# A change to a kernel

A Trainium2 kernel in raw Bass. Each change is traced through the code before it is run; then its result is given, and at the end why.

## The inputs

From the reference program:

~~~python
kernel_name = 'mk_gnn_preln_d2_gnn_r32_62fa8a'
~~~

The reference program's inputs, by name, type and shape:

~~~text
x: float32 [1250, 128]
src: int32 [20000]
dst: int32 [20000]
edge_attr_4: float32 [20000, 4]
L0_gnn_W: float32 [128, 128]
L0_gnn_b_W: float32 [128]
L0_gnn_a_src: float32 [128]
L0_gnn_a_dst: float32 [128]
L0_gnn_a_b: float32 [1]
L0_gnn_res_W: float32 [128, 128]
L0_gnn_res_b: float32 [128]
L0_gnn_Wi: float32 [384, 128]
L0_gnn_Wh_g: float32 [384, 128]
L0_gnn_bi: float32 [384]
L0_gnn_bh: float32 [384]
L1_gnn_W_edge: float32 [4, 128, 128]
L1_gnn_b_edge: float32 [4, 128]
L1_gnn_W_ih: float32 [384, 128]
L1_gnn_W_hh: float32 [384, 128]
L1_gnn_b_ih: float32 [384]
L1_gnn_b_hh: float32 [384]
~~~

## The kernel

This version passes the check below. Parts that the changes do not touch are left out, as marked.

~~~python
from contextlib import ExitStack
from collections import namedtuple
import numpy as np
import concourse.bass as bass
from concourse import mybir
ALU = mybir.AluOpType
ACT = mybir.ActivationFunctionType
AX = mybir.AxisListType
F32 = mybir.dt.float32
F16 = mybir.dt.float16
BF16 = mybir.dt.bfloat16
F8 = mybir.dt.float8e4
I32 = mybir.dt.int32
U16 = mybir.dt.uint16
P = 128
N = 1250
E = 20000
TYPES = 4
STEPS = 4
NT = -(-N // P)
NP = NT * P
LAST = N - (NT - 1) * P
ET = -(-E // P)
EFULL = E // P
EREST = E - EFULL * P
GROUP = 6
LANE_PARTS = 3
SIXTH = 10923
WIN = 64
NW = NP // WIN
ETP = -(-ET // GROUP) * GROUP
assert all((n * SIXTH) >> 16 == n // GROUP for n in range(2 * P))
SLOTS = NW * ETP
CELLS = NT * WIN
HALF = CELLS // 2
# ... lines 36 to 38 left out
SPLIT = 4096.0
# ... lines 40 to 43 left out
EPS = 1e-5
# ... lines 45 to 47 left out
W_GAT, W_RES, W_GI, W_GH, W_EDGE, W_IH, W_HH, NWT = 0, 1, 2, 5, 8, 12, 15, 18
B_W, A_SRC, A_DST, B_RES, B_GI, B_GH, B_IH, B_HH, B_EDGE, NB = 0, 1, 2, 3, 4, 7, 10, 13, 16, 20
def build(nc, x, src, dst, attr, W, b_W, a_src, a_dst, a_b, res_W, res_b, Wi, Wh_g, bi, bh,
          W_edge, b_edge, W_ih, W_hh, b_ih, b_hh, out):
    with ExitStack() as ctx:
        def sb(name, shape, dt):
            return ctx.enter_context(nc.sbuf_tensor(name, shape, dt))
# ... lines 55 to 60 left out
        ident = sb("ident", [P, P], F32)
        diff = sb("diff", [P, P], F32)
        ones = sb("ones", [P, P], F32)
        iota = sb("iota", [P, CELLS], F16)
        iota_w = sb("iota_w", [P, NW], F32)
        base_w = sb("base_w", [P, NW], F32)
        row_up = sb("row_up", [P, 2], F32)
# ... lines 68 to 74 stand in the diff
        a_rows = sb("a_rows", [P, P], F32)
        far = sb("far", [P, 1], F32)
        store = sb("store", [P, ETP * P], BF16)
        used = [0]
        def carve(shape, dt, size):
            lo, n = used[0], size * int(np.prod(shape))
# ... lines 81 to 92 left out
        best = carve([2, P], F32, 4)
# ... lines 94 to 110 left out
        win_hi = sb("win_hi", [P, 2], F32)
        below = sb("below", [P, 2, NW], F32)
        above = sb("above", [P, 2, NW], F32)
# ... lines 114 to 122 stand in the diff
        packed = sb("packed", [P, NT * P], U16)
        wide = sb("wide", [P, NT * P + (TYPES + 1) * ETP], F32)
        pair_sum = sb("pair_sum", [P, NT * P], U16)
# ... lines 126 to 132 left out
        deg = sb("deg", [TYPES, NP], F32)
        absent = sb("absent", [P, NT * P], F32)
        masked = absent
        s_rows = sb("s_rows", [P, NT * P], F32)
# ... lines 137 to 143 left out
        denom_r = sb("denom_r", [P, 1], F32)
        s_dst = sb("s_dst", [P, NT], F32)
        ab_col = sb("ab_col", [P, 1], F32)
# ... lines 147 to 157 stand in the diff
        rstd = sb("rstd", [P, NT], F32)
        nmr = sb("nmr", [P, NT], F32)
        count32 = wide[:, 0:NT * P]
# ... lines 161 to 169 left out
        wn = sb("wn", [P, NWT, P], F32)
        wT = sb("wT", [P, NWT, P], F32)
        brow = sb("brow", [NB, P], F32)
        bcol = sb("bcol", [P, NB], F32)
        gb = sb("gb", [P, 2, 4], F32)
        bedge = sb("bedge", [TYPES, P], F32)
        outn = wn[:, 0:NT]
        big = ps("big", [P, 4, 512])
        small = ps("small", [P, 4, 512])
        psA, psB, psC, psD = (small[:, q] for q in range(4))
        smallf = small[:].rearrange("p b c -> p (b c)")
        bigf = big[:].rearrange("p b c -> p (b c)")
        L = sems("ld_", "attr src dst x w0 w1 w2 w3 w4 w5 w6 bias ab bedge out")
# ... lines 183 to 189 stand in the diff
        T = sems("t_", "ps hi lo init init_lo")
        X = sems("x_", "ps sum stats hT_ps hT")
        F = sems("f_", "ps out")
        V = sems("v_", "total total_ps verdict general")
        Z = sems("z_", "weights cells slot pair window counts sums kept biased zero nodes nodes_sb taken")
        block = ctx.enter_context(nc.Block())
        def fwin(f):
            return f.rearrange("p (i d) -> p i d", i=NT)
        def there(n):
# ... lines 199 to 208 stand in the diff
            return (n * 2 + half) * ETP + k * GROUP + u
        def cell_banks(layer, q):
            if layer == 1:
                return psC, psD
            return ((big[:, 2], big[:, 3]), (psB, psC))[q]
# ... lines 214 to 220 stand in the diff
            sp.wait_ge(C.pads, 4)
            for v, t, s in ((dst, dst_r, L.dst), (src, src_r, L.src)):
                sp.dma_start(t[:, 0], v[0:P * P].rearrange("(k e) -> k e", e=P)).then_inc(s, 16)
# ... lines 224 to 226 left out
            sp.dma_start(attr_r[:, 0], attr[0:P * P].rearrange("(k e) t -> k e t", e=P)).then_inc(L.attr, 16)
            sp.dma_start(attr_r[0:rest, 1], attr[P * P:EFULL * P].rearrange("(k e) t -> k e t", e=P)
                         ).then_inc(L.attr, 16)
            sp.dma_start(attr_r[rest:rest + 1, 1, 0:EREST],
                         attr[EFULL * P:E].rearrange("(k e) t -> k e t", k=1)).then_inc(L.attr, 16)
            sp.dma_start(xn[:, 0:NT - 1], x[0:(NT - 1) * P].rearrange("(i p) d -> p i d", p=P)).then_inc(L.x, 16)
            sp.dma_start(xn[0:LAST, NT - 1], x[(NT - 1) * P:N]).then_inc(L.x, 16)
            for c in range(NCH):
# ... lines 235 to 238 left out
                else:
                    sp.dma_start(out[c * CH:c * CH + P], outn[:, 2 * c]).then_inc(L.out, 16)
                    sp.dma_start(out[c * CH + P:N], outn[0:LAST, 2 * c + 1]).then_inc(L.out, 16)
            sp.wait_ge(L.out, 16 * (NCH + 1))
        @block.gpsimd
        def _(pool):
            g = nc.gpsimd
            g.memset(dst_r, PAD_DST).then_inc(C.pads, 1)
            g.memset(src_r[:, 1], 0).then_inc(C.pads, 1)
            g.memset(attr_r[:, 1], 0.0).then_inc(C.pads, 1)
            g.memset(xn[:, NT - 1], 0.0).then_inc(C.pads, 1)
            kw = dict(allow_small_or_imprecise_dtypes=True)
            g.iota(diff[:], pattern=[[1, P]], base=0, channel_multiplier=-1, **kw).then_inc(C.iota, 1)
            g.iota(iota_w[:], pattern=[[1, NW]], base=0, channel_multiplier=0, **kw).then_inc(C.iota, 1)
            g.iota(base_w[:], pattern=[[CELLS, NW]], base=0, channel_multiplier=0, **kw).then_inc(C.iota, 1)
# ... lines 254 to 262 stand in the diff
            g.memset(Wh[:, :, P:P + 1], 1.0).then_inc(C.const, 1)
            g.memset(pick[:], 0.0).then_inc(C.pool0, 1)
# ... lines 265 to 284 stand in the diff
                    last = g.tensor_tensor(cell_w[:, half], fields[:, 2],
                                           base_w[:, bass.ds(2 * J + half, 1)].to_broadcast([P, ETP]), ALU.subtract)
                last.then_inc(Z.cells, 1)
# ... lines 288 to 299 left out
        def _(act):
# ... lines 301 to 318 left out
            def layernorm_relu(r, tiles=range(NT)):
                act.wait_ge(S0.norm, r + 1)
                for i in tiles:
                    last = a.activation(hn[:, i], xn[:, i], ACT.Relu, bias=nmr[:, i:i + 1],
                                        scale=rstd[:, i:i + 1])
# ... lines 324 to 347 left out
            def exponentials(n):
                act.wait_ge(K.shift, n + 1)
                if later(n):
                    act.wait_ge(K.probT, n)
                a.activation(exp_a[:], masked[:], ACT.Exp, bias=shift_col[:, 0:1])
                a.activation(exp_b[:], masked[:], ACT.Exp, bias=shift_col[:, 1:2], scale=SLOPE).then_inc(K.exps, 1)
            def probs_out(n):
                act.wait_ge(K.probT, n + 1)
                if later(n):
                    act.wait_ge(K.agg, n)
                a.copy(probT[:], smallf[:, 0:NP]).then_inc(K.probsb, 1)
            def attn_out(n, J):
                act.wait_ge(K.recip, n + 1)
                a.activation(attn[:, bass.ds(J, 1)].rearrange("p a d -> p (a d)"), psD[:, 0:P], ACT.Copy,
# ... lines 362 to 368 stand in the diff
                if there(J - 3):
                    probs_out(J - 3)
                if there(J - 4):
                    attn_out(J - 4, J - 4)
                if there(J - 2):
                    exponentials(J - 2)
                if there(J):
                    evac(J, 0)
                if there(J - 1):
# ... lines 378 to 415 stand in the diff
                if not first:
                    act.wait_ge(G.ee, g - 1)
                a.activation(rz[:, q, 0], bank_rz[:, 0:CH], ACT.Tanh, bias=gb[:, layer, 0:1], scale=0.5)
                a.activation(rz[:, q, 1], bank_rz[:, CH:2 * CH], ACT.Tanh, bias=gb[:, layer, 1:2], scale=0.5)
                a.activation(hnb[:, q], bank_n[:, CH:2 * CH], ACT.Identity, bias=gb[:, layer, 3:4],
                             scale=0.5).then_inc(G.rz, 1)
# ... lines 422 to 426 left out
            def first_cells(after_first):
                cell_gates(0, 0, 0, True)
                after_first()
                for c in range(NCH):
                    if c + 1 < NCH:
                        cell_gates(0, c + 1, (c + 1) % 2, c == 0)
                    cell_new(c, c % 2, c < 2)
            def slow_counts(n):
                act.wait_ge(Z.window, 2 * n + 3)
                o = count32.rearrange("p (i d) -> p i d", i=NT)
                for half in range(2):
                    last = a.copy(o[:, :, half * WIN:(half + 1) * WIN].rearrange("p (b i) d -> p b i d", b=2),
                                  big[:, 2 * half:2 * half + 2, 0:HALF].rearrange("p b (i d) -> p b i d", d=WIN))
                last.then_inc(Z.counts, 1)
# ... lines 441 to 446 stand in the diff
                    slow_counts(J)
                    absences(NT + J)
                    counts_out(NT + J)
                    exponentials(NT + J)
                    probs_out(NT + J)
# ... lines 452 to 458 stand in the diff
                a.activation(h16[0][:, tiles, 0], hn[:, tiles], ACT.Copy, scale=SPLIT).then_inc(T.init, 1)
            act.wait_ge(X.hT_ps, 1)
            a.copy(hT[:], smallf[:, 0:NP]).then_inc(X.hT, 1)
            def b_out(s, c, parity):
# ... lines 463 to 465 left out
                a.activation(Bs[:, q].rearrange("p (q t) n -> p q (t n)", q=2), big[:, 2 * q:2 * q + 2],
                             ACT.Copy, scale=UNIT / SPLIT).then_inc(G.B_sb, 1)
            def split_hi(s, c, k, parity):
                act.wait_ge(T.ps, NCH * s + k + 1)
                a.activation(h16[parity][:, 2 * c:2 * c + 2, 0],
                             psB[:, 0:CH].rearrange("p (i d) -> p i d", d=P), ACT.Copy,
                             scale=SPLIT).then_inc(T.hi, 1)
# ... lines 473 to 507 left out
        def _(dve):
            v = nc.vector
            n = [0]
            def link(ins):
                n[0] += 1
                ins.then_inc(S0.chain, 1)
                dve.wait_ge(S0.chain, n[0])
# ... lines 515 to 529 left out
            v.tensor_tensor(ranks[:, :, 1], below[:], row_down[:].unsqueeze(2).to_broadcast([P, 2, NW]),
                            ALU.mult).then_inc(S0.ranks, 1)
            dve.wait_ge(L.src, 48)
            v.tensor_scalar(tmp_i[:, 2], src_r, 7, 6, ALU.logical_shift_right, ALU.logical_shift_left)
            link(v.tensor_scalar(tmp_i[:, 3], src_r, P - 1, None, ALU.bitwise_and))
# ... lines 535 to 540 stand in the diff
                last = v.tensor_tensor(notb[:, t], attr_r[:, :, :, t], best, ALU.is_lt)
            link(last)
            link(v.tensor_tensor(notb[:, 1], notb[:, 1], notb[:, 0], ALU.mult))
            link(v.tensor_tensor(notb[:, 2], notb[:, 2], notb[:, 1], ALU.mult))
            link(v.tensor_scalar(fields_r[:, 1], notb[:, 0], float(BASE - 1), 1.0, ALU.mult, ALU.add))
            link(v.scalar_tensor_tensor(fields_r[:, 1], notb[:, 1], float(BASE ** 2 - BASE), fields_r[:, 1],
# ... lines 547 to 566 stand in the diff
            link(last)
# ... lines 568 to 591 stand in the diff
                dve.sem_inc(K.taken, 1)
                with dve.Fori(0, tiles, GROUP) as k:
# ... lines 594 to 615 left out
            def row_max(n, J):
# ... lines 617 to 631 left out
                v.scalar_tensor_tensor(shift_col[:, 1:2], sd, SLOPE, lmax_col[:], ALU.mult,
                                       ALU.subtract).then_inc(K.shift, 1)
            def weigh(n):
                dve.wait_ge(K.exps, n + 1)
                v.tensor_tensor(exp_a[:], exp_a[:], exp_b[:], ALU.max).then_inc(K.larger, 1)
                dve.wait_ge(K.larger, n + 1)
                dve.wait_ge(K.counted, n + 1)
                v.tensor_tensor(exp_a[:], exp_a[:], count[:], ALU.mult).then_inc(K.probs, 1)
            def reciprocals(n):
                dve.wait_ge(K.agg, n + 1)
                v.tensor_scalar(denom[:], psD[:, P:P + 1], 1e-30, None, ALU.max).then_inc(K.denom, 1)
                dve.wait_ge(K.denom, n + 1)
# ... lines 644 to 668 stand in the diff
            v.tensor_reduce(total[:, 1:2], excess_sum[:], AX.X, ALU.add).then_inc(V.total, 1)
            dve.wait_ge(V.total_ps, 1)
            v.tensor_scalar(verdict[:, 0:1], big[0:1, 0, 0:1], float(E), None, ALU.not_equal)
# ... lines 672 to 678 stand in the diff
                    dve.wait_ge(G.vv, g)
                v.scalar_tensor_tensor(uu, rz[:, q, 0], 1.0, hnb[:, q], ALU.add, ALU.mult).then_inc(G.uu, 1)
# ... lines 681 to 683 left out
                v.scalar_tensor_tensor(vv[:, q], cell_banks(layer, q)[1][:, 0:CH], gb[:, layer, 2:3], uu,
                                       ALU.add, ALU.add).then_inc(G.vv, 1)
            def cell_back(c, g, q):
                dve.wait_ge(G.n, g + 1)
                cs = slice(c * CH, (c + 1) * CH)
                v.tensor_tensor(dd, hT[:, cs], nn[:, q], ALU.subtract).then_inc(G.dd, 1)
# ... lines 690 to 707 left out
            def first_cells(after_first):
                for c in range(NCH):
                    cell_front(0, c, c % 2, c < 2)
                    if c == 0:
                        after_first()
                    if c + 2 < NCH:
                        attention_in(c + 2)
                    if c > 0:
                        cell_back(c - 1, c - 1, (c - 1) % 2)
                    if c > 1:
                        layer_sum(c - 2)
                cell_back(NCH - 1, NCH - 1, (NCH - 1) % 2)
                layer_sum(NCH - 2)
                layer_sum(NCH - 1)
            def slow_hots(n, kind):
                dve.wait_ge(Z.cells, n + 1)
                dve.sem_inc(Z.taken, 1)
                for half in range(2):
                    with dve.Fori(0, ETP // GROUP) as k:
                        for u in range(GROUP):
                            dve.wait_ge(Z.slot, slow_edges(n, half, k, u) + 1)
# ... lines 729 to 731 left out
                            v.tensor_scalar(lane_slot[:, u], iota[:, 0:P],
                                            fields[:, 0, bass.ds(GROUP * k + u, 1)], None,
                                            ALU.is_equal).then_inc(Z.pair, 1)
# ... lines 735 to 742 stand in the diff
                v.memset(by_type[:, TYPES * ETP:], 1.0).then_inc(Z.weights, 1)
                dve.wait_ge(Z.weights, 1)
# ... lines 745 to 748 left out
                    reciprocals(NT + J)
                attention_in(0)
# ... lines 751 to 756 stand in the diff
            dve.wait_ge(X.stats, NCH)
# ... lines 758 to 763 stand in the diff
            for k, tiles in enumerate((slice(0, EARLY), slice(EARLY, NT))):
                dve.wait_ge(T.init, k + 1)
                v.scalar_tensor_tensor(h16[0][:, tiles, 1], hn[:, tiles], SPLIT, h16[0][:, tiles, 0], ALU.mult,
                                       ALU.subtract).then_inc(T.init_lo, 1)
            dve.wait_ge(X.hT, 1)
            dve.wait_ge(S0.bias2, 1)
            def split_lo(s, c, k, parity):
                dve.wait_ge(T.hi, NCH * s + k + 1)
                v.scalar_tensor_tensor(h16[parity][:, 2 * c:2 * c + 2, 1],
                                       psB[:, 0:CH].rearrange("p (i d) -> p i d", d=P), SPLIT,
                                       h16[parity][:, 2 * c:2 * c + 2, 0], ALU.mult,
                                       ALU.subtract).then_inc(T.lo, 1)
# ... lines 776 to 818 left out
            for c in range(NCH):
                dve.wait_ge(F.ps, c + 1)
                v.tensor_tensor(outn[:, 2 * c:2 * c + 2], xn[:, 2 * c:2 * c + 2],
                                (psB, psC)[c % 2][:, 0:CH].rearrange("p (i d) -> p i d", d=P),
                                ALU.add).then_inc(F.out, 1)
        @block.tensor
        def _(pe):
            t_ = nc.tensor
            mm = t_.matmul
            pe.wait_ge(C.ident, 1)
            pe.wait_ge(S0.ranks, 1)
            for b in range(2):
# ... lines 831 to 877 stand in the diff
                for b in range(2):
                    mm(big[:, 2 * half + b, 0:HALF], zero16[:, 0:P], zero16[:], start=True, stop=False,
                       skip_group_check=True)
                first, tiles, ahead = tiles_of
                with pe.Fori(0, tiles, GROUP) as k:
                    tile = nc.s_assert_within(first + k, 0, ETP - GROUP, skip_runtime_bounds_check_because=
                                              "first is a tile of edges, and the groups from it on end within ETP")
                    before = pe.snap(ahead + k)
                    for u in range(0, GROUP, 2):
                        pe.wait_ge(K.pair, before + u + 2)
                        for slot in (u, u + 1):
                            for b in range(2):
                                last = mm(big[:, 2 * half + b, 0:HALF],
                                          lane_hot[:, bass.ds(tile + slot, 1)].rearrange("p a l -> p (a l)"),
                                          cell_hot[:, slot, b * HALF:(b + 1) * HALF],
# ... lines 893 to 905 stand in the diff
                                  stop=(b == 1), skip_group_check=True)
                last.then_inc(K.countT, 1)
            def prob_turn(n, counted):
                pe.wait_ge(K.probs, n + 1)
                pe.wait_ge(K.absent, counted)
                pe.wait_ge(K.counted, counted)
                for i in range(NT):
                    last = t_.transpose(smallf[:, i * P:(i + 1) * P], exp_a[:, i * P:(i + 1) * P], ident[:])
                last.then_inc(K.probT, 1)
            def aggregate(n):
                pe.wait_ge(K.probsb, n + 1)
                if later(n):
                    pe.wait_ge(K.attn, n)
                for i in range(NT):
                    last = mm(psD[:, 0:P + 1], probT[:, i * P:(i + 1) * P], Wh[:, i], start=(i == 0),
# ... lines 921 to 978 stand in the diff
                bank_rz, bank_n = cell_banks(layer, q)
                r, z, nx, nh = bank_rz[:, 0:CH], bank_rz[:, CH:2 * CH], bank_n[:, 0:CH], bank_n[:, CH:2 * CH]
# ... lines 981 to 991 left out
            def residual(c):
# ... lines 993 to 995 left out
                mm(big[:, c % 2, 0:CH], wT[:, W_RES], hT[:, c * CH:(c + 1) * CH], start=True, stop=False,
                   skip_group_check=True)
                for i in range(2):
                    last = mm(big[:, c % 2, i * P:(i + 1) * P], attn[:, 2 * c + i], ident[:], start=False, stop=(i == 1),
                              skip_group_check=True)
                last.then_inc(G.a_ps, 1)
            def nodes_turn(c):
                pe.wait_ge(G.h, c + 1)
                if c >= 2:
                    pe.wait_ge(X.sum, c - 1)
                for i in range(2):
# ... lines 1007 to 1027 stand in the diff
                    for b in range(2):
                        mm(big[:, 2 * half + b, 0:HALF], zero16[:, 0:P], zero16[:], start=True, stop=False,
                           skip_group_check=True)
                    with pe.Fori(0, ETP // GROUP) as k:
                        for u in range(GROUP):
                            pe.wait_ge(Z.pair, slow_edges(n, half, k, u) + 1)
# ... lines 1034 to 1041 left out
                    last.then_inc(Z.window, 1)
            def slow_count_turn(n, J):
                pe.wait_ge(Z.counts, J + 2)
                pe.wait_ge(K.probsb, n)
                for i in range(NT):
                    last = t_.transpose(smallf[:, i * P:(i + 1) * P], count32[:, i * P:(i + 1) * P], ident[:])
                last.then_inc(K.countT, 1)
# ... lines 1049 to 1057 stand in the diff
                pe.sem_inc(Z.biased, 1)
                with pe.Fori(0, NT) as J:
                    slow_window(J)
                    slow_count_turn(NT + J, J)
# ... lines 1062 to 1072 stand in the diff
            for lo, hi in spans():
                last = mm(bigf[:, lo:hi], bedge[:], deg[:, lo:hi], start=True, stop=True)
            last.then_inc(S0.bias2_ps, 1)
            pe.wait_ge(X.sum, NCH)
# ... lines 1077 to 1080 left out
            last.then_inc(X.hT_ps, 1)
            pe.wait_ge(S0.bias2, 1)
# ... lines 1083 to 1210 left out
~~~

## The check

Each version is built for the chip and then run in the instruction-level simulator with its race detector on. The run must end, and the outputs must be finite and agree with the reference within bounds. A version can fail by a data race, a semaphore race, a deadlock, NaN or inf, wrong values, a read of memory that it has not written, or a refusal by the build. The simulator fills memory that was never written with NaN and refuses most reads of bytes that still belong to an earlier tile.

## Change 1, to the kernel above

~~~diff
--- before.py
+++ after.py
@@ -68,7 +68,6 @@
         row_down = sb("row_down", [P, 2], F32)
         zero16 = sb("zero16", [P, HALF], BF16)
         pick = sb("pick", [P, TYPES, TYPES], F16)
-        eps = sb("eps", [P, NT], F32)
         power = sb("power", [P, NT], F32)
         few = sb("few", [P, 1], F32)
         ident16 = sb("ident16", [P, P], F16)
@@ -114,9 +113,8 @@
         ranks = sb("ranks", [P, 2, 2, NW], F32)
         best40 = sb("best40", [2 * NW, 1], F32)
         rg_i = sb("rg_i", [1, 2, NW], I32)
-        rg_f = sb("rg_f", [1, 3, NW], F32)
-        one_row = sb("one_row", [1, NW], F32)
-        table = sb("table", [1, 3, NW], I32)
+        rg_f = sb("rg_f", [1, 2, NW], F32)
+        table = sb("table", [1, NW], I32)
         fields = sb("fields", [P, 3, ETP], F32)
         cell_w = sb("cell_w", [P, 2, ETP], F32)
         cell_hot = sb("cell_hot", [P, GROUP, CELLS], BF16)
@@ -147,11 +145,14 @@
         xn = sb("xn", [P, NT, P], F32)
         hn = sb("hn", [P, NT, P], F32)
         hT = sb("hT", [P, NP], F32)
-        WhT = sb("WhT", [P, NP], F32)
+        probT = sb("probT", [P, NP], F32)
+        w_gat = sb("w_gat", [P, P + 1], F32)
+        b_cols = sb("b_cols", [P, P], F32)
+        proj = sb("proj", [P, 4], F32)
+        dst_bias = sb("dst_bias", [P, 1], F32)
         Wh = sb("Wh", [P, NT, P + 1], F32)
         attn = sb("attn", [P, NT, P], F32)
-        probT = WhT
-        biasT = WhT
+        biasT = probT
         stats = sb("stats", [P, NT, 6], F32)
         mv = sb("mv", [P, NT, 2], F32)
         var_e = sb("var_e", [P, NT], F32)
@@ -183,7 +184,7 @@
         C = sems("c_", "iota pads const ident ident16 pool0 free")
         S0 = sems("s0_", "chain rows ranks ranks_T best best_T table fields_T fields "
                   "w_T w_sb bias_sb hn stats var rstd norm lanes "
-                  "h_T h_sb WhT_ps WhT Wh_T Wh a_rows s_ps s_rows s_dst bias2_ps bias2")
+                  "h_T h_sb b_cols proj_ps proj folded Wh_ps Wh s_ps s_rows s_dst bias2_ps bias2")
         K = sems("k_", "cellw taken pair slot window evac digits conv countT absent counted excess rowmax logit "
                  "lmax shift exps larger probs probT probsb agg denom recip attn deg degsb")
         G = sems("g_", "B_ps B_sb a_ps aS gates rz uu vv n dd ee h turn")
@@ -199,10 +200,10 @@
             return not isinstance(n, int) or 0 <= n < NT
         def later(n, k=1):
             return not isinstance(n, int) or n >= k
-        def edge_tiles(eng, j):
-            return (eng.value_load(table[0:1, 0, j:j + 1]),
-                    eng.value_load(table[0:1, 1, j:j + 1]),
-                    eng.value_load(table[0:1, 2, j:j + 1], min_val=0, max_val=SLOTS))
+        def edge_tiles(eng, j, ahead):
+            word = eng.value_load(table[0:1, j:j + 1], min_val=0, max_val=256 * (ETP + 1))
+            first, tiles = eng.snap(word & 255), eng.snap(word >> 8)
+            return (first, tiles, ahead), eng.snap(ahead + tiles)
         def slow_tile(s, J, t):
             return NT + (s * NT + J) * TYPES + t
         def slow_edges(n, half, k, u):
@@ -214,7 +215,7 @@
         def nodes_bank(c):
             return (psA, psD)[c % 2][:, 0:CH]
         def degree_bank(n):
-            return big[0:TYPES, 2 + n // 4 % 2]
+            return big[0:TYPES, (2, 1, 0)[(n + 2) // 4]]
         @block.sync
         def _(sp):
             rest = EFULL - P
@@ -254,9 +255,7 @@
             g.iota(row_up[:], pattern=[[P, 2]], base=1, channel_multiplier=1, **kw).then_inc(C.iota, 1)
             g.iota(row_down[:], pattern=[[-P, 2]], base=2 * P, channel_multiplier=-1, **kw).then_inc(C.iota, 1)
             g.iota(iota[:], pattern=[[1, CELLS]], base=0, channel_multiplier=0, **kw).then_inc(C.iota, 1)
-            g.memset(one_row[:], 1.0).then_inc(C.const, 1)
             g.memset(zero16[:], 0.0).then_inc(C.const, 1)
-            g.memset(eps[:], EPS).then_inc(C.const, 1)
             g.memset(power[:], -0.5).then_inc(C.const, 1)
             g.memset(few[:], 1.0 - BASE).then_inc(C.const, 1)
             g.memset(ones[:], 1.0).then_inc(C.const, 1)
@@ -265,20 +264,10 @@
             pool.wait_ge(C.pool0, 1)
             for t in range(TYPES):
                 g.memset(pick[:, t, t:t + 1], UNIT).then_inc(C.const, 1)
-            def window_cells(j, half):
-                if later(j, 2):
-                    pool.wait_ge(K.window, j - 1)
-                g.tensor_tensor(cell_w[:, half], fields[:, 2],
-                                base_w[:, bass.ds(j, 1)].to_broadcast([P, ETP]), ALU.subtract).then_inc(K.cellw, 1)
             def norm_scale(r):
-                pool.wait_ge(S0.stats, r + 1)
-                g.tensor_tensor(var_e[:], mv[:, :, 1], eps[:], ALU.add).then_inc(S0.var, 1)
                 pool.wait_ge(S0.var, r + 1)
                 g.tensor_tensor(rstd[:], var_e[:], power[:], ALU.pow).then_inc(S0.rstd, 1)
             norm_scale(0)
-            pool.wait_ge(S0.fields, 2)
-            for j in range(NW):
-                window_cells(j, j % 2)
             def slow_cells(n, J):
                 pool.wait_ge(Z.window, 2 * n + 1)
                 for half in range(2):
@@ -362,7 +351,7 @@
                              scale=denom_r[:, 0:1]).then_inc(K.attn, 1)
             def degrees(lo, hi):
                 act.wait_ge(K.deg, hi)
-                a.copy(deg[:, lo * P:hi * P], degree_bank(lo)[:, 0:(hi - lo) * P]).then_inc(K.degsb, 1)
+                a.copy(deg[:, lo * P:hi * P], degree_bank(lo)[:, (lo + 2) % 4 * P:(lo + 2) % 4 * P + (hi - lo) * P]).then_inc(K.degsb, 1)
             def turn(J):
                 if there(J - 1):
                     evac(J - 1, 1)
@@ -378,38 +367,40 @@
                     absences(J - 1)
                     counts_out(J - 1, count_sum[:, J - 1:J])
                     excesses(J - 1)
-            def weights(k):
+            act.wait_ge(S0.w_T, 1)
+            a.copy(w_gat[:, 0:P], psA[:, 0:P])
+            a.copy(wT[:, W_RES], psA[:, P:2 * P]).then_inc(S0.w_sb, 1)
+            a.copy(bcol[:], psA[:, 2 * P:2 * P + NB]).then_inc(S0.bias_sb, 1)
+            act.wait_ge(C.const, 5 + TYPES)
+            act.wait_ge(S0.bias_sb, 1)
+            a.activation(b_cols[:], ones[:], ACT.Copy, scale=bcol[:, B_W:B_W + 1]).then_inc(S0.b_cols, 1)
+            act.wait_ge(S0.proj_ps, 1)
+            a.copy(proj[:], psA[:, 0:4]).then_inc(S0.proj, 1)
+            act.wait_ge(S0.proj, 1)
+            act.wait_ge(L.ab, 16)
+            a.copy(w_gat[:, P:P + 1], proj[:, 1:2])
+            a.activation(dst_bias[:], proj[:, 3:4], ACT.Identity, bias=ab_col[:, 0:1])
+            a.activation(a_rows[:], ones[:], ACT.Copy, scale=proj[:, 0:1]).then_inc(S0.folded, 1)
+            for k in range(4):
                 act.wait_ge(S0.w_T, 2 + k)
-                a.copy(wT[:, 2 + 4 * k:6 + 4 * k], big[:, k % 2].rearrange("p (m o) -> p m o", o=P)
-                       ).then_inc(S0.w_sb, 1)
-            act.wait_ge(S0.w_T, 1)
-            a.copy(wT[:, 0:2], psD[:, 0:2 * P].rearrange("p (m o) -> p m o", o=P)).then_inc(S0.w_sb, 1)
-            a.copy(bcol[:], psD[:, 2 * P:2 * P + NB]).then_inc(S0.bias_sb, 1)
+                a.copy(wT[:, 2 + 4 * k:6 + 4 * k], big[:, k].rearrange("p (m o) -> p m o", o=P)).then_inc(S0.w_sb, 1)
             layernorm_relu(0)
             act.wait_ge(S0.h_T, 1)
             a.copy(hT[:], smallf[:, 0:NP]).then_inc(S0.h_sb, 1)
-            act.wait_ge(S0.WhT_ps, 1)
-            act.wait_ge(S0.bias_sb, 1)
-            a.activation(WhT[:], smallf[:, 0:NP], ACT.Identity, bias=bcol[:, B_W:B_W + 1]).then_inc(S0.WhT, 1)
-            act.wait_ge(C.const, 7 + TYPES)
-            a.activation(a_rows[:], ones[:], ACT.Copy, scale=bcol[:, A_SRC:A_SRC + 1]).then_inc(S0.a_rows, 1)
+            act.wait_ge(S0.Wh_ps, 1)
+            act.wait_ge(S0.folded, 1)
+            tiles3 = small[:, 0:3, 0:3 * (P + 1)].rearrange("p b (i o) -> p b i o", o=P + 1)
+            a.copy(Wh[:, 0:9, 0:P].rearrange("p (b i) o -> p b i o", b=3), tiles3[:, :, :, 0:P])
+            a.copy(Wh[:, 9, 0:P], psD[:, 0:P]).then_inc(S0.Wh, 1)
+            a.activation(s_dst[:, 0:9].rearrange("p (b i) -> p b i", b=3), tiles3[:, :, :, P], ACT.Identity,
+                         bias=dst_bias[:, 0:1])
+            a.activation(s_dst[:, 9:10], psD[:, P:P + 1], ACT.Identity, bias=dst_bias[:, 0:1]).then_inc(S0.s_dst, 1)
+            turn(0)
             act.wait_ge(S0.s_ps, 1)
-            act.wait_ge(L.ab, 16)
-            a.copy(s_rows[:], smallf[:, 0:NP]).then_inc(S0.s_rows, 1)
-            a.activation(s_dst[:], psD[:, 0:NT], ACT.Identity, bias=ab_col[:, 0:1]).then_inc(S0.s_dst, 1)
-            act.wait_ge(S0.Wh_T, 1)
-            a.copy(Wh[:, :, 0:P], smallf[:, 0:NP].rearrange("p (i o) -> p i o", o=P)).then_inc(S0.Wh, 1)
-            for J in range(NT + 1):
+            a.activation(s_rows[:], smallf[:, 0:NP], ACT.Identity, bias=proj[:, 2:3]).then_inc(S0.s_rows, 1)
+            for J in range(1, NT + 2):
                 turn(J)
-            weights(0)
-            weights(1)
-            degrees(0, 4)
-            turn(NT + 1)
-            weights(2)
-            weights(3)
-            degrees(4, 8)
-            turn(NT + 2)
-            degrees(8, 10)
+            degrees(0, 2)
             def cell_gates(layer, g, q, first=False):
                 bank_rz, bank_n = cell_banks(layer, q)
                 act.wait_ge(G.gates, g + 1)
@@ -441,6 +432,7 @@
             act.wait_ge(V.general, 1)
             flag = act.value_load(general[0:1, 0:1], min_val=0, max_val=1)
             with act.If(flag):
+                turn(NT + 2)
                 attn_out(NT - 1, NT - 1)
                 act.wait_ge(Z.weights, 1)
                 with act.Fori(0, NT) as J:
@@ -452,7 +444,10 @@
                     attn_out(NT + J, J)
                 first_cells(lambda: None)
             with act.If(1 - flag):
+                turn(NT + 2)
                 first_cells(lambda: attn_out(NT - 1, NT - 1))
+            degrees(2, 6)
+            degrees(6, 10)
             for k, tiles in enumerate((slice(0, EARLY), slice(EARLY, NT))):
                 layernorm_relu(1, range(tiles.start, tiles.stop))
                 act.wait_ge(S0.hn, 2 + k)
@@ -535,6 +530,8 @@
             v.tensor_copy(fields_r[:, 0], tmp_i[:, 3])
             link(v.tensor_tensor(tmp_i[:, 1], tmp_i[:, 1], tmp_i[:, 2], ALU.bitwise_or))
             v.scalar_tensor_tensor(fields_r[:, 2], win_r, float(CELLS), tmp_i[:, 1], ALU.mult, ALU.add)
+            dve.wait_ge(S0.ranks_T, 1)
+            v.tensor_reduce(best40[:], psA[0:2 * NW, 0:2 * P], AX.X, ALU.max).then_inc(S0.best, 1)
             dve.wait_ge(L.attr, 48)
             link(v.tensor_reduce(best, attr_r, AX.X, ALU.max))
             for t in range(3):
@@ -547,20 +544,6 @@
                                         ALU.mult, ALU.add))
             v.scalar_tensor_tensor(fields_r[:, 1], notb[:, 2], float(BASE ** 3 - BASE ** 2), fields_r[:, 1],
                                    ALU.mult, ALU.add).then_inc(S0.rows, 1)
-            dve.wait_ge(S0.ranks_T, 1)
-            v.tensor_reduce(best40[:], psA[0:2 * NW, 0:2 * P], AX.X, ALU.max).then_inc(S0.best, 1)
-            dve.wait_ge(S0.best_T, 1)
-            dve.wait_ge(C.const, 7 + TYPES)
-            up, down = psB[0:1, 0:NW], psB[0:1, NW:2 * NW]
-            link(v.tensor_scalar(rg_f[:, 1], down, -1.0, 2.0 * P, ALU.mult, ALU.add))
-            link(v.tensor_tensor(rg_f[:, 0], rg_f[:, 1], up, ALU.min))
-            link(v.tensor_tensor(rg_f[:, 1], up, rg_f[:, 0], ALU.subtract))
-            link(v.tensor_scalar(rg_i[:, 0], rg_f[:, 1], GROUP - 1.0, float(SIXTH), ALU.add, ALU.mult))
-            link(v.tensor_scalar(rg_i[:, 1], rg_i[:, 0], 16, None, ALU.logical_shift_right))
-            link(v.tensor_scalar(rg_f[:, 1], rg_i[:, 1], 1.0, float(GROUP), ALU.max, ALU.mult))
-            link(v.tensor_tensor_scan(rg_f[:, 2], one_row[:], rg_f[:, 1], 0.0, ALU.mult, ALU.add))
-            link(v.tensor_tensor(rg_f[:, 2], rg_f[:, 2], rg_f[:, 1], ALU.subtract))
-            v.tensor_copy(table[:], rg_f[:]).then_inc(S0.table, 1)
             dve.wait_ge(L.x, 32)
             for i in range(NT):
                 last = v.bn_stats(stats[:, i], xn[:, i])
@@ -568,24 +551,44 @@
             for i in range(NT):
                 last = v.bn_aggr(mv[:, i], stats[:, i])
             last.then_inc(S0.stats, 1)
+            def variances(r):
+                dve.wait_ge(S0.stats, r + 1)
+                v.tensor_scalar(var_e[:], mv[:, :, 1], EPS, None, ALU.add).then_inc(S0.var, 1)
             def layernorm(r):
                 dve.wait_ge(S0.rstd, r + 1)
                 v.scalar_tensor_tensor(nmr[:], mv[:, :, 0], -1.0, rstd[:], ALU.mult, ALU.mult).then_inc(S0.norm, 1)
+            def window_cells(j, half):
+                if j >= 2:
+                    dve.wait_ge(K.pair, ends[j - 2])
+                v.tensor_scalar(cell_w[:, half], fields[:, 2], -float(CELLS * j), None, ALU.add).then_inc(K.cellw, 1)
+            variances(0)
+            dve.wait_ge(S0.best_T, 1)
+            dve.wait_ge(C.const, 5 + TYPES)
+            up, down = psB[0:1, 0:NW], psB[0:1, NW:2 * NW]
+            link(v.tensor_scalar(rg_f[:, 1], down, -1.0, 2.0 * P, ALU.mult, ALU.add))
+            link(v.tensor_tensor(rg_f[:, 0], rg_f[:, 1], up, ALU.min))
+            link(v.tensor_tensor(rg_f[:, 1], up, rg_f[:, 0], ALU.subtract))
+            link(v.tensor_scalar(rg_i[:, 0], rg_f[:, 1], GROUP - 1.0, float(SIXTH), ALU.add, ALU.mult))
+            link(v.tensor_scalar(rg_i[:, 1], rg_i[:, 0], 16, None, ALU.logical_shift_right))
+            link(v.tensor_scalar(rg_f[:, 1], rg_i[:, 1], 1.0, 256.0 * GROUP, ALU.max, ALU.mult))
+            v.tensor_tensor(table[:], rg_f[:, 1], rg_f[:, 0], ALU.add).then_inc(S0.table, 1)
             dve.wait_ge(S0.fields, 2)
+            window_cells(0, 0)
+            window_cells(1, 1)
+            layernorm(0)
             part = ETP // LANE_PARTS
             for k in range(0, ETP, part):
                 v.tensor_tensor(lane_hot[:, k:k + part],
                                 iota[:, 0:P].unsqueeze(1).to_broadcast([P, part, P]),
                                 fields[:, 0, k:k + part].unsqueeze(2).to_broadcast([P, part, P]),
                                 ALU.is_equal).then_inc(S0.lanes, 1)
-                if k == 0:
-                    layernorm(0)
-            dve.wait_ge(S0.bias_sb, 1)
-            for l, (gi, gh) in enumerate(((B_GI, B_GH), (B_IH, B_HH))):
-                link(v.tensor_tensor(gb[:, l, 0:2], bcol[:, gi:gi + 2], bcol[:, gh:gh + 2], ALU.add))
-                v.tensor_scalar(gb[:, l, 0:2], gb[:, l, 0:2], 0.5, None, ALU.mult)
-                v.tensor_copy(gb[:, l, 2:3], bcol[:, gi + 2:gi + 3])
-                link(v.tensor_scalar(gb[:, l, 3:4], bcol[:, gh + 2:gh + 3], 0.5, None, ALU.mult))
+            def gate_biases():
+                dve.wait_ge(S0.bias_sb, 1)
+                for l, (gi, gh) in enumerate(((B_GI, B_GH), (B_IH, B_HH))):
+                    link(v.tensor_tensor(gb[:, l, 0:2], bcol[:, gi:gi + 2], bcol[:, gh:gh + 2], ALU.add))
+                    v.tensor_scalar(gb[:, l, 0:2], gb[:, l, 0:2], 0.5, None, ALU.mult)
+                    v.tensor_copy(gb[:, l, 2:3], bcol[:, gi + 2:gi + 3])
+                    link(v.tensor_scalar(gb[:, l, 3:4], bcol[:, gh + 2:gh + 3], 0.5, None, ALU.mult))
             def one_hots(j, half, tiles_of):
                 first, tiles, ahead = tiles_of
                 dve.wait_ge(K.cellw, j + 1)
@@ -644,25 +647,35 @@
                 if later(n):
                     dve.wait_ge(K.attn, n)
                 v.reciprocal(denom_r[:], denom[:]).then_inc(K.recip, 1)
+            def next_range(j):
+                if j < NW:
+                    ranges[j], ends[j] = edge_tiles(dve, j, ends[j - 1])
             def turn(J):
                 if there(J):
                     one_hots(2 * J, 0, ranges[2 * J])
                 if there(J - 1):
                     read_digits(J - 1)
-                for j in (2 * J + 1, 2 * J + 2):
-                    if j < NW:
-                        ranges[j] = edge_tiles(dve, j)
+                if there(J + 1):
+                    window_cells(2 * J + 2, 0)
                 if there(J - 2):
                     weigh(J - 2)
+                next_range(2 * J + 1)
+                next_range(2 * J + 2)
                 if there(J):
                     one_hots(2 * J + 1, 1, ranges[2 * J + 1])
                 if there(J - 1):
                     row_max(J - 1, J - 1)
+                if there(J + 1):
+                    window_cells(2 * J + 3, 1)
                 if there(J - 3):
                     reciprocals(J - 3)
-            ranges = {0: edge_tiles(dve, 0)}
+            dve.wait_ge(S0.table, 1)
+            ranges, ends = {}, {-1: 0}
+            next_range(0)
             for J in range(NT + 1):
                 turn(J)
+                if J == 0:
+                    gate_biases()
             dve.wait_ge(K.counted, NT)
             dve.wait_ge(K.excess, NT)
             v.tensor_reduce(total[:, 0:1], count_sum[:], AX.X, ALU.add)
@@ -672,7 +685,6 @@
             v.tensor_scalar(verdict[:, 1:2], big[0:1, 0, 1:2], 0.0, None, ALU.is_gt).then_inc(V.verdict, 1)
             dve.wait_ge(V.verdict, 1)
             v.tensor_tensor(general[:], verdict[:, 0:1], verdict[:, 1:2], ALU.max).then_inc(V.general, 1)
-            turn(NT + 1)
             def cell_front(layer, g, q, first=False):
                 dve.wait_ge(G.rz, g + 1)
                 if later(g):
@@ -735,8 +747,8 @@
             dve.wait_ge(V.general, 1)
             flag = dve.value_load(general[0:1, 0:1], min_val=0, max_val=1)
             with dve.If(flag):
+                turn(NT + 1)
                 turn(NT + 2)
-                dve.wait_ge(K.deg, NT)
                 for t in range(TYPES):
                     v.tensor_scalar(by_type[:, t * ETP:(t + 1) * ETP], fields[:, 1], float(BASE ** t), None,
                                     ALU.is_equal)
@@ -751,6 +763,7 @@
                 attention_in(1)
                 first_cells(lambda: None)
             with dve.If(1 - flag):
+                turn(NT + 1)
                 attention_in(0)
                 attention_in(1)
                 first_cells(lambda: turn(NT + 2))
@@ -758,6 +771,7 @@
             for i in range(NT):
                 last = v.bn_aggr(mv[:, i], stats[:, i])
             last.then_inc(S0.stats, 1)
+            variances(1)
             layernorm(1)
             dve.wait_ge(S0.bias2_ps, 1)
             v.tensor_copy(biasT[:], bigf[:, 0:NP]).then_inc(S0.bias2, 1)
@@ -831,47 +845,54 @@
                 last = t_.transpose(psA[0:2 * NW, b * P:(b + 1) * P],
                                     ranks[:, b].rearrange("p u w -> p (u w)"), ident[:])
             last.then_inc(S0.ranks_T, 1)
+            pe.wait_ge(S0.best, 1)
+            t_.transpose(psB[0:1, 0:2 * NW], best40[:], ident[0:2 * NW, 0:2 * NW]).then_inc(S0.best_T, 1)
             pe.wait_ge(S0.rows, 1)
             for f in range(3):
                 for b in range(2):
                     o = (psC, psC, psD)[f][:, (f % 2) * 2 * P + b * P:(f % 2) * 2 * P + (b + 1) * P]
                     last = t_.transpose(o, fields_r[:, f, b], ident[:])
             last.then_inc(S0.fields_T, 1)
-            pe.wait_ge(S0.best, 1)
-            t_.transpose(psB[0:1, 0:2 * NW], best40[:], ident[0:2 * NW, 0:2 * NW]).then_inc(S0.best_T, 1)
             def spans():
                 for lo in range(0, NP, 512):
                     yield lo, min(NP, lo + 512)
-            pe.wait_ge(S0.table, 1)
-            pe.wait_ge(S0.fields, 2)
             pe.wait_ge(L.bias, 16 * 9)
             pe.wait_ge(L.w0, 16)
             pe.wait_ge(L.w1, 16)
             for m in range(2):
-                t_.transpose(psD[:, m * P:(m + 1) * P], wn[:, m], ident[:])
-            t_.transpose(psD[:, 2 * P:2 * P + NB], brow[:], ident[0:NB, 0:NB]).then_inc(S0.w_T, 1)
+                t_.transpose(psA[:, m * P:(m + 1) * P], wn[:, m], ident[:])
+            t_.transpose(psA[:, 2 * P:2 * P + NB], brow[:], ident[0:NB, 0:NB]).then_inc(S0.w_T, 1)
+            for s in (L.w2, L.w3, L.w4, L.w5, L.w6):
+                pe.wait_ge(s, 16)
+            for k in range(4):
+                for m in range(4):
+                    last = t_.transpose(big[:, k, m * P:(m + 1) * P], wn[:, 2 + 4 * k + m], ident[:])
+                last.then_inc(S0.w_T, 1)
+            pe.wait_ge(S0.bias_sb, 1)
+            pe.wait_ge(S0.b_cols, 1)
+            mm(psA[:, 0:2], wn[:, W_GAT], bcol[:, A_SRC:A_DST + 1], start=True, stop=True, skip_group_check=True)
+            mm(psA[:, 2:4], b_cols[:], bcol[:, A_SRC:A_DST + 1], start=True, stop=True,
+               skip_group_check=True).then_inc(S0.proj_ps, 1)
+            pe.wait_ge(S0.table, 1)
+            pe.wait_ge(S0.fields, 2)
+            pe.wait_ge(S0.proj, 1)
             pe.wait_ge(S0.hn, 1)
             for i in range(NT):
                 last = t_.transpose(smallf[:, i * P:(i + 1) * P], hn[:, i], ident[:])
             last.then_inc(S0.h_T, 1)
             pe.wait_ge(S0.h_sb, 1)
-            pe.wait_ge(S0.w_sb, 1)
-            for lo, hi in spans():
-                last = mm(smallf[:, lo:hi], wT[:, W_GAT], hT[:, lo:hi], start=True, stop=True)
-            last.then_inc(S0.WhT_ps, 1)
-            pe.wait_ge(S0.WhT, 1)
-            pe.wait_ge(S0.bias_sb, 1)
+            pe.wait_ge(S0.folded, 1)
             for i in range(NT):
-                mm(psD[:, i:i + 1], WhT[:, i * P:(i + 1) * P], bcol[:, A_DST:A_DST + 1], start=True, stop=True,
-                   skip_group_check=True)
-            pe.wait_ge(S0.a_rows, 1)
-            for lo, hi in spans():
-                last = mm(smallf[:, lo:hi], a_rows[:], WhT[:, lo:hi], start=True, stop=True)
-            last.then_inc(S0.s_ps, 1)
-            pe.wait_ge(S0.s_rows, 1)
-            for i in range(NT):
-                last = t_.transpose(smallf[:, i * P:(i + 1) * P], WhT[:, i * P:(i + 1) * P], ident[:])
-            last.then_inc(S0.Wh_T, 1)
+                o = small[:, i // 3, i % 3 * (P + 1):(i % 3 + 1) * (P + 1)]
+                mm(o, hT[:, i * P:(i + 1) * P], w_gat[:], start=True, stop=False, skip_group_check=True)
+                last = mm(o[:, 0:P], ones[0:1, :], brow[B_W:B_W + 1], start=False, stop=True, skip_group_check=True)
+            last.then_inc(S0.Wh_ps, 1)
+            def score_rows():
+                pe.wait_ge(S0.Wh, 1)
+                pe.wait_ge(S0.s_dst, 1)
+                for lo, hi in spans():
+                    last = mm(smallf[:, lo:hi], a_rows[:], hT[:, lo:hi], start=True, stop=True)
+                last.then_inc(S0.s_ps, 1)
             def window(j, half, tiles_of):
                 if later(j, 2):
                     pe.wait_ge(K.evac, j - 1)
@@ -893,13 +914,15 @@
                                           start=False, stop=False, skip_group_check=True)
                         last.then_inc(K.slot, 2)
                 for b in range(2):
-                    last = mm(big[:, 2 * half + b, 0:HALF], zero16[:, 0:P], zero16[:], start=False, stop=True,
+                    last = mm(big[:, 2 * half + b, 0:2], zero16[:, 0:P], zero16[:, 0:2], start=False, stop=True,
                               skip_group_check=True)
                 last.then_inc(K.window, 1)
             def count_turn(n):
                 pe.wait_ge(K.conv, n + 1)
                 if n >= 2:
                     pe.wait_ge(K.probsb, n - 1)
+                else:
+                    pe.wait_ge(S0.s_rows, 1)
                 for i in range(NT):
                     for b in range(2):
                         last = mm(smallf[:, i * P:(i + 1) * P], pair_f8[:, i, :, b], ident16[:], start=(b == 0),
@@ -921,58 +944,44 @@
                               stop=(i == NT - 1), skip_group_check=True)
                 last.then_inc(K.agg, 1)
             def degrees(lo, hi):
-                pe.wait_ge(K.degsb, lo // 8)
                 for n in range(lo, hi):
                     for k in range(TYPES * NT):
                         t, i = k // NT, k % NT
-                        last = mm(degree_bank(n)[:, n % 4 * P:(n % 4 + 1) * P], pick[:, t],
+                        last = mm(degree_bank(n)[:, (n + 2) % 4 * P:(n + 2) % 4 * P + P], pick[:, t],
                                   A8[:, t % 2, i, n * P:(n + 1) * P, t // 2],
                                   start=(k == 0), stop=(k == TYPES * NT - 1), skip_group_check=True)
                     last.then_inc(K.deg, 1)
+            ahead = [0]
+            def next_window(j, half):
+                tiles_of, ahead[0] = edge_tiles(pe, j, ahead[0])
+                window(j, half, tiles_of)
             def turn(J):
                 if there(J):
-                    window(2 * J, 0, edge_tiles(pe, 2 * J))
+                    next_window(2 * J, 0)
+                if J == 0:
+                    score_rows()
                 if there(J - 1):
                     count_turn(J - 1)
                 if there(J - 3):
                     aggregate(J - 3)
                 if there(J):
-                    window(2 * J + 1, 1, edge_tiles(pe, 2 * J + 1))
+                    next_window(2 * J + 1, 1)
                 if there(J - 2):
                     prob_turn(J - 2, min(J, NT))
-            def weights(k):
-                if k >= 2:
-                    pe.wait_ge(S0.w_sb, k)
-                for m in range(4):
-                    last = t_.transpose(big[:, k % 2, m * P:(m + 1) * P], wn[:, 2 + 4 * k + m], ident[:])
-                last.then_inc(S0.w_T, 1)
             pe.wait_ge(S0.lanes, LANE_PARTS)
-            pe.wait_ge(C.const, 7 + TYPES)
-            pe.wait_ge(S0.Wh, 1)
-            pe.wait_ge(S0.s_dst, 1)
             pe.wait_ge(C.ident16, 1)
+            pe.wait_ge(S0.w_sb, 5)
             pe.sem_inc(K.slot, GROUP)
             for J in range(NT):
                 turn(J)
             pe.wait_ge(K.evac, NW)
-            for s in (L.w2, L.w3, L.w4, L.w5, L.w6):
-                pe.wait_ge(s, 16)
-            weights(0)
-            weights(1)
-            count_turn(NT - 1)
-            aggregate(NT - 3)
-            degrees(0, 4)
-            prob_turn(NT - 2, NT)
-            weights(2)
-            weights(3)
-            degrees(4, 8)
-            aggregate(NT - 2)
+            degrees(0, 1)
+            turn(NT)
             pe.wait_ge(V.total, 1)
-            pe.wait_ge(S0.w_sb, 4)
             mm(big[:, 0, 0:2], ones[:], total[:], start=True, stop=True,
                skip_group_check=True).then_inc(V.total_ps, 1)
-            prob_turn(NT - 1, NT)
-            degrees(8, 10)
+            aggregate(NT - 2)
+            degrees(1, 2)
             def gates(layer, c, g, q, back=0):
                 wx, wh = ((W_GI, W_GH), (W_IH, W_HH))[layer]
                 h = hT[:, c * CH:(c + 1) * CH]
@@ -1007,21 +1016,24 @@
                     last = t_.transpose(nodes_bank(c)[:, i * P:(i + 1) * P],
                                         hT[:, c * CH + i * P:c * CH + (i + 1) * P], ident[:])
                 last.then_inc(X.ps, 1)
-            def first_cells(after_first):
+            def first_cells(before_first, after_first):
                 residual(0)
                 residual(1)
-                pe.wait_ge(K.degsb, 3)
-                pe.wait_ge(K.probsb, NT)
+                before_first()
+                pe.wait_ge(K.degsb, 1)
                 for c in range(NCH):
                     gates(0, c, c, c % 2, back=2 * (c >= 2))
                     if c == 0:
                         after_first()
+                        pe.wait_ge(K.probsb, NT)
                     if c + 2 < NCH:
                         residual(c + 2)
                     if c >= 2:
                         nodes_turn(c - 2)
+                degrees(2, 3)
                 nodes_turn(NCH - 2)
                 nodes_turn(NCH - 1)
+                degrees(3, 10)
             def slow_window(n):
                 for half in range(2):
                     pe.wait_ge(Z.counts, n + 1)
@@ -1049,9 +1061,9 @@
             pe.wait_ge(V.general, 1)
             flag = pe.value_load(general[0:1, 0:1], min_val=0, max_val=1)
             with pe.If(flag):
+                prob_turn(NT - 1, NT)
                 aggregate(NT - 1)
-                pe.wait_ge(S0.w_sb, 5)
-                pe.wait_ge(K.degsb, 3)
+                pe.wait_ge(K.degsb, 1)
                 pe.sem_inc(Z.slot, GROUP)
                 pe.sem_inc(Z.window, 1)
                 pe.sem_inc(Z.counts, 1)
@@ -1062,11 +1074,11 @@
                     prob_turn(NT + J, NT + J + 1)
                     aggregate(NT + J)
                 pe.wait_ge(K.attn, 2 * NT)
-                first_cells(lambda: None)
+                first_cells(lambda: None, lambda: None)
             with pe.If(1 - flag):
-                pe.wait_ge(S0.w_sb, 5)
-                first_cells(lambda: aggregate(NT - 1))
+                first_cells(lambda: prob_turn(NT - 1, NT), lambda: aggregate(NT - 1))
             pe.wait_ge(L.bedge, 16)
+            pe.wait_ge(K.degsb, 3)
             pe.wait_ge(G.aS, NCH)
             pe.wait_ge(G.rz, NCH)
             pe.wait_ge(G.vv, NCH)
~~~

### Trace

1. Hunks in order.
   - Buffers: `eps`, `one_row` and `WhT` go; `rg_f` and `table` shrink. `w_gat`, `b_cols`, `proj`, `dst_bias` and an own `probT` come, and `biasT` aliases `probT`.
   - Semaphores are renamed. `edge_tiles` unpacks one word. `degree_bank` uses big banks 2, 1, 0.
   - Pool: two const memsets, `window_cells` and the eps add go.
   - Act: new weight, projection, Wh and s_rows order; `degrees` split (0,2), (2,6), (6,10); `turn(NT + 2)` goes into both branches.
   - DVE: `best40` earlier, packed table, `variances`, `window_cells`, gate biases after turn 0, `turn(NT + 1)` in the branches.
   - PE: weights in psA and big 0-3, folded projections, `score_rows` in turn 0, 2-column closing matmul, degrees spread out, `prob_turn(NT - 1)` moved.

2. Const count. Increments left: zero16, power, few, ones, Wh = 5, plus 4 picks = 9. Both waits ask `5 + TYPES` = 9. PE no longer waits on C.const itself. It waits `S0.b_cols`, which Act raises after `act.wait_ge(C.const, 5 + TYPES)`, before using zero16, ones, pick or Wh. Closed.

3. Bank psA. The ranks transposes write psA; DVE reduces and raises S0.best; PE waits `S0.best` before writing the weights into psA. Act copies three pieces and raises w_sb, then bias_sb, then b_cols. PE waits bias_sb and b_cols before `mm(psA[:, 0:2], ...)`. ScalarE is strict FIFO by the Trainium skill's PSUM page, so its earlier reads are finished. The second matmul's `start=True` clears only bits; nothing accumulates in columns 0:2. Then `S0.proj` precedes the hn transposes into banks 0-2. psB was read by DVE before `S0.table`, and psC/psD before `S0.fields, 2`; PE waits both. Closed.

4. Projection algebra. lhsT = `wn[:, W_GAT]` with rows out and columns in gives W^T a_src and W^T a_dst. `b_cols` holds b[k] across columns, so columns 2:4 are b·a_src and b·a_dst on every partition. `a_rows` takes column 0, `w_gat[:, P]` column 1, the s_rows bias column 2, and `dst_bias` column 3 plus ab. All match the old scores. Each first read follows proj or folded. `wT[:, 0]` is now unwritten; its printed user, the old WhT product, is gone.

5. Wh tiles. For i = 0, 4, 9: bank 0 columns 0:129, bank 1 columns 129:258, bank 3 columns 0:129. Three tiles take 387 of 512 columns. Does the next tile's `start=True` wipe a partial sum? Tile i's bias matmul is issued before tile i+1's start, so its group is complete. The bias operands `ones[0:1]` and `brow[0:1]` both start at partition 0. Act reads banks 0-2 as [3,3,128] and psD alone, after Wh_ps and folded. `score_rows` waits Wh and s_dst before rewriting banks 0-2. Closed.

6. Startup order. Act `turn(0)` evacuates window 0, then waits `S0.s_ps`. PE issues window 0, then `score_rows`, whose waits Act raised before turn(0). PE's window 1 has no evac wait, and window 2 needs evac 1, already given. `count_turn(0)` and `(1)` wait `S0.s_rows`, so the row scores leave smallf before counts enter. PE waits `S0.w_sb, 5` (1 + 4) before windows use big. No cycle.

7. Packed table. The word is tiles·256 + first, with tiles = max(groups, 1)·6. tiles ≤ 162, and first stays below 256 for a range that fits ETP. Examples: first 0, tiles 6 gives 1536; first 100, tiles 60 gives 15460. `& 255` and `>> 8` return them. The maximum is below 256·163. Values are exact in fp32. The running `ahead + tiles` equals the removed exclusive scan. Both loading engines wait S0.table.

8. cell_w moved to DVE. For J = 0, `window_cells(2, 0)` follows one_hots(0) and waits `K.pair` ≥ `ends[0]`; that is its own finished reading, since pair counts one per tile as PE's `before + u + 2` shows. `window_cells(3, 1)` uses `ends[1]`, set by next_range(1). At J = 8 it makes 18 and 19; at J = 9 none. cellw rises in order 1..20. Slow Pool cells read fields without their own wait, but follow Z.window from PE, which waited fields.

9. Variance. DVE waits stats and raises var; Pool's pow waits var; `layernorm` waits rstd. The round 1 rewrite of var_e follows that rstd wait. Closed.

10. Closing matmul of 2 columns. Could Act read columns 2:320 too early? The skill's TensorE page has MATMULs complete in program order, so K.window on the last one covers them. Adding zero changes nothing.

11. Degrees banks. n = 0, 1 → bank 2, columns 256:512; n = 2..5 → bank 1; n = 6..9 → bank 0. Act's slices use the same formula, two, four and four blocks. `degrees(0, 1)` runs after `K.evac, NW`, with conv 9 already waited; it needs only destination tile 0 of A8. Bank 2 is reused by gates(0), q = 0, after `K.degsb, 1`. Total uses bank 0.

12. Is bank 1 still holding residual(3) when `degrees(2, 3)` writes? Residuals 3 and 4 use banks 1 and 0, and DVE reads them in attention_in. Before degrees, gates for c = 4 has been issued. The waits in gates are left out; its input is the attention chunk, so it has to follow G.aS 5 to compute at all. Act then reads after deg 6 and deg 10, and PE waits `K.degsb, 3` before bias2 rewrites bigf. A8 at 51200 bytes cannot fit the 41472-byte store if its shape is 2·NT·NP·2, so carve reuse does not reach it.

13. Tail order, fast branch. Act turn(11): probs_out(8) needs probT 9 (PE turn 10), attn_out(7) needs recip 8 (DVE turn 10), exponentials(9) needs shift 10. None needs DVE turn(11). After the verdict: DVE weigh(9) → PE prob_turn(9) → Act probs_out(9) → aggregate(9). reciprocals(8) needs agg 9, issued before the branch. prob_turn(9) overwrites smallf after aggregate(8) waited probsb 9. Gates c = 1 on psB/psC follow `K.probsb, NT`. No cycle.

14. Slow branch: prob_turn(9) and aggregate(9) pair with Act turn(12) and DVE turns 11 and 12. The removed `K.deg` wait stood before the by_type writes; its purpose lies in left-out lines.

15. Growth is below 1 KiB: roughly 1048 bytes of new columns less about 360. No printed step yields a fault. The riskiest access is the late degree write into banks 1 and 0, closed by G.aS ahead of gates(4) and by `K.degsb, 3`. The forecast is a pass, with the unseen gate waits as the remaining doubt.

Verdict before the run: it passes the check (chance of passing: 80 in 100).

### Result

The version passed the check. It also gave the right result on a Trainium2 chip.

## Why change 1 passed

A near version failed with a data race:

~~~text
RaceCondition: Single-core race (core 0)
WRITE(cell_w) without proper synchronization with prior op READ(cell_w) which is DVE instruction #93, but this WRITE is only synchronized with DVE instructions through #92.
Prior Instruction I-1173 : DVE TensorScalarPtr out=[dt.bfloat16@cell_hot_set:[[3840, 128], [1, 640]]] in=[dt.float16@iota_set:[[640, 128], [1, 640]], dt.float32@cell_w_set:R[DVE_tmp_1180][[324, 128], [1, 1]], dt.float32@fields_set:R[DVE_tmp_1186][[486, 128], [1, 1]]] op0=AluOpType.is_equal reverse0=False op1=AluOpType.mult reverse1=False apply_transpose=False is_tensor_scalar_addr=False is_scalar_tensor_tensor=False is_tensor_tensor_scan=False negate_second_output=False 
[cut]
~~~

From that version to this one:

~~~diff
--- before.py
+++ after.py
@@ -559,4 +559,6 @@
                 v.scalar_tensor_tensor(nmr[:], mv[:, :, 0], -1.0, rstd[:], ALU.mult, ALU.mult).then_inc(S0.norm, 1)
             def window_cells(j, half):
+                if j >= 2:
+                    dve.wait_ge(K.pair, ends[j - 2])
                 v.tensor_scalar(cell_w[:, half], fields[:, 2], -float(CELLS * j), None, ALU.add).then_inc(K.cellw, 1)
             variances(0)
@@ -646,4 +648,7 @@
                     dve.wait_ge(K.attn, n)
                 v.reciprocal(denom_r[:], denom[:]).then_inc(K.recip, 1)
+            def next_range(j):
+                if j < NW:
+                    ranges[j], ends[j] = edge_tiles(dve, j, ends[j - 1])
             def turn(J):
                 if there(J):
@@ -655,18 +660,17 @@
                 if there(J - 2):
                     weigh(J - 2)
-                for j in (2 * J + 1, 2 * J + 2):
-                    if j < NW:
-                        ranges[j], ahead[0] = edge_tiles(dve, j, ahead[0])
+                next_range(2 * J + 1)
+                next_range(2 * J + 2)
                 if there(J):
                     one_hots(2 * J + 1, 1, ranges[2 * J + 1])
+                if there(J - 1):
+                    row_max(J - 1, J - 1)
                 if there(J + 1):
                     window_cells(2 * J + 3, 1)
-                if there(J - 1):
-                    row_max(J - 1, J - 1)
                 if there(J - 3):
                     reciprocals(J - 3)
-            ranges, ahead = {}, [0]
             dve.wait_ge(S0.table, 1)
-            ranges[0], ahead[0] = edge_tiles(dve, 0, 0)
+            ranges, ends = {}, {-1: 0}
+            next_range(0)
             for J in range(NT + 1):
                 turn(J)
@@ -1058,5 +1062,5 @@
             flag = pe.value_load(general[0:1, 0:1], min_val=0, max_val=1)
             with pe.If(flag):
-                turn(NT + 1)
+                prob_turn(NT - 1, NT)
                 aggregate(NT - 1)
                 pe.wait_ge(K.degsb, 1)
~~~

The easiest place to break is `cell_w`, a two-slot buffer whose writer moved from Pool to DVE. `window_cells(j, half)` overwrites the slot that `one_hots` for window `j - 2` still uses as a per-partition scalar. The old Pool form waited for `K.window`. The new form is kept right by `dve.wait_ge(K.pair, ends[j - 2])`, where `ends` is the running total of tiles. For j = 2 it waits until all tiles of window 0 have raised `K.pair`; for j = 3 it uses `ends[1]`, which `next_range` sets before `one_hots(2 * J + 1, 1, ...)`.

The near version lacked that wait and kept only the latest total in `ahead[0]`. Its message names the read: a DVE `TensorScalarPtr` that writes `cell_hot` from `iota`, `cell_w` and `fields`, which is DVE instruction #93, while the later write is ordered only through #92. The writer's line is cut; of the printed writers of `cell_w`, only `window_cells` differs between the two versions. So the checker did not take DVE program order as ordering a read before a following write. That rule comes from the message.

The VectorE page describes a DRAIN after every DVE operation, but says the DRAIN does not make a read-after-write safe; it does not settle this write-after-read. What the near version does on a chip is not run.

The trace in hindsight. Step 8 decided it: it found that `window_cells(2, 0)` waits for `ends[0]`, which is the point where the near version failed, and that `window_cells(3, 1)` has `ends[1]` in time. Step 15 ranked the late degree writes as riskier; the near run points to `cell_w` instead. Recounts hold: 9 const increments, 387 of 512 columns, 162 tiles, 1048 bytes added against 360 removed.

Step 12 inferred the gate waits and the shape of `A8` from left-out lines, step 8 the increment inside `one_hots`, and step 14 left the purpose of the removed `K.deg` wait open. The pass shows no fault from these on the path that ran, but it does not show the left-out lines; no output shows whether the `general` branch ran.

To carry over. When a buffer's rewrite moves onto the engine that reads it, check that it still waits on a semaphore covering the last read of that slot. In this checker program order on DVE did not count, and the wait needs the total for that window, not merely the latest one.
